# First raw-Bass version of the pre-LayerNorm graph layer: streamed statistics pass, similarity and adjacency build, degree normalisation, and a pipelined per-batch project and aggregate loop

A Trainium2 kernel in raw Bass, reviewed for correctness before it was run.

## The reference

~~~python
import numpy as np
import jax
import jax.numpy as jnp
def _softmax(x, axis=-1):
    return jax.nn.softmax(x, axis=axis)
def _gelu(x):
    return jax.nn.gelu(x, approximate=True)
def _silu(x):
    return jax.nn.silu(x)
def _sigmoid(x):
    return jax.nn.sigmoid(x)
def _layernorm(x, axis=-1, eps=1e-05):
    m = jnp.mean(x, axis=axis, keepdims=True)
    v = jnp.var(x, axis=axis, keepdims=True)
    return (x - m) / jnp.sqrt(v + eps)
def _scatter_add(tgt, idx, src, axis=0):
    return tgt.at[idx].add(src)
def _segment_sum(src, seg, n):
    return jax.ops.segment_sum(src, seg, n)
kernel_name = 'mk_adj_preln_d1_adj_r2_481446'
def setup_inputs(seed: int=0):
    np.random.seed(seed)
    _w = jnp.asarray
    def _rec_inputs():
        import jax
        import jax.numpy as jnp
        _gk = jax.random.key(seed)
        x = 7.22e-05 + 1 * jax.random.normal(jax.random.fold_in(_gk, 1), (64, 128, 1024), jnp.float32)
        _a = jax.random.bernoulli(jax.random.fold_in(_gk, 2), 0.125, (128, 128))
        _a = jnp.logical_or(_a, jnp.swapaxes(_a, -1, -2))
        _a = jnp.logical_or(_a, jnp.eye(128, dtype=bool))
        _af = _a.astype(jnp.float32)
        _af = _af * jax.random.uniform(jax.random.fold_in(_gk, 3), (128, 128), jnp.float32, 0.05, 0.27663)
        adj = _af
        return (x, adj)
    x, adj = _rec_inputs()
    def _L0_gnn_setup():
        import jax, jax.numpy as jnp
        import numpy as np
        N, B, T = (1024, 16, 128)
        key = jax.random.key(seed)
        k1, k2, k3, k4 = jax.random.split(key, 4)
        x = jax.random.normal(k1, (B, T, N), dtype=jnp.float32)
        weight = jax.random.normal(k2, (T, T), dtype=jnp.float32) * (1.0 / np.sqrt(T))
        bias = jax.random.normal(k3, (T,), dtype=jnp.float32) * 0.01
        u = jax.random.uniform(k4, (N * N, 2), dtype=jnp.float32, minval=1e-06, maxval=1.0 - 1e-06)
        gumbel = -jnp.log(-jnp.log(u))
        return {'x': x, 'weight': weight, 'bias': bias, 'gumbel': gumbel}
    _L0_gnn_all = _L0_gnn_setup()
    _L0_gnn_in = {k: v for k, v in _L0_gnn_all.items() if k in ('bias', 'gumbel')}
    del _L0_gnn_all
    return {'x': x, 'adj': adj, 'L0_gnn_bias': _L0_gnn_in['bias'], 'L0_gnn_gumbel': _L0_gnn_in['gumbel']}
def reference(x, adj, L0_gnn_bias, L0_gnn_gumbel):
    import jax
    import jax.numpy as jnp
    def _L0_gnn_ref(x, weight, bias, gumbel):
        import jax, jax.numpy as jnp
        import numpy as np
        N, B, T = (1024, 16, 128)
        xp = jnp.transpose(x, (2, 0, 1))
        n = xp.shape[0]
        xs = jax.lax.stop_gradient(xp)
        x_avg = xs.mean(axis=1)
        x_norm = x_avg / jnp.maximum(jnp.linalg.norm(x_avg, axis=-1, keepdims=True), 1e-12)
        sim = (x_norm @ x_norm.T + 1.0) * 0.5
        sim_flat = sim.reshape(-1)
        score0 = sim_flat + gumbel[:, 0]
        score1 = 1.0 - sim_flat + gumbel[:, 1]
        adj = (score0 > score1).astype(xp.dtype).reshape(n, n)
        adj_sym = jnp.clip(adj + adj.T, 0.0, 1.0)
        nmask = jnp.clip(adj_sym + jnp.eye(n, dtype=xp.dtype), 0.0, 1.0)
        common = nmask @ nmask.T
        max_common = common.max()
        valid = adj_sym * (common > 1.0).astype(xp.dtype) > 0
        struct = jnp.where(valid, common / max_common * common, 0.0)
        W = adj * struct
        deg = W.sum(axis=0)
        dinv = jnp.where(deg > 0, deg ** (-0.5), 0.0)
        Wn = dinv[:, None] * W * dinv[None, :]
        xw = jnp.einsum('nbt,to->nbo', xp, weight)
        out = jnp.einsum('sd,sbt->dbt', Wn, xw) + bias
        return jnp.transpose(out, (1, 2, 0))
    h = jnp.maximum(_layernorm(x, axis=-1), 0.0)
    x = x + _L0_gnn_ref(h, adj, L0_gnn_bias, L0_gnn_gumbel)
    return x
_drawn_inputs = setup_inputs
def setup_inputs(seed=0):
    import zlib
    import numpy as np
    out = dict(_drawn_inputs(seed))
    spreads = {}
    factors = {'L0_gnn_bias': 8.0, 'L0_gnn_gumbel': 3.781}
    for name, (base, spread) in spreads.items():
        noise = np.random.default_rng([zlib.crc32(name.encode()), seed]).standard_normal(out[name].shape)
        drawn = base * np.exp(spread * noise) if base else spread * noise
        out[name] = jnp.asarray(drawn.astype(out[name].dtype))
    for name, factor in factors.items():
        out[name] = (out[name] * factor).astype(out[name].dtype)
    return out
~~~

## The kernel

A first version; none has passed the check yet.

The kernel computes the whole residual graph layer on one core with hand-placed SBUF and PSUM and explicit semaphores. A first pass streams `x` through a four-slot ring, computes LayerNorm statistics and sums the ReLU output in PSUM. The adjacency, common-neighbour counts, edge weights and degrees are then built on chip. A second pass reloads `x` one batch at a time and runs the projection and aggregation as split float32r matmuls. The projection of batch b+1 is issued ahead of the aggregation of batch b, so all five engines overlap.

~~~python
from contextlib import ExitStack
import concourse.bass as bass
from concourse import mybir
ALU = mybir.AluOpType
ACT = mybir.ActivationFunctionType
F32 = mybir.dt.float32
F32R = mybir.dt.float32r
BF16 = mybir.dt.bfloat16
F16 = mybir.dt.float16
AX_X = mybir.AxisListType.X
RMAX = bass.bass_isa.ReduceOp.max
ds = bass.ds
EPS = 1e-5
NORM_MIN = 1e-12
DEG_MIN = 1e-6
def gnn_program(nc, x, weight, bias, gumbel, out):
    B, T, N = x.shape
    P = 128
    S = N // P
    H = N // 2
    G = 4
    RING = 4
    STEPS = B // G // RING
    CHUNKS_STEP = S // STEPS
    XB = 4
    assert T == P and B % (G * RING) == 0 and S % STEPS == 0 and CHUNKS_STEP == 2 and B % XB == 0
    x_btn = x.rearrange("b t n -> t b n")
    out_btn = out.rearrange("b t n -> t b n")
    gumbel_rows = gumbel.rearrange("(c p n) k -> p c n k", p=P, n=N)
    bias_col = bias.rearrange("(t a) -> t a", a=1)
    with ExitStack() as ctx:
        top = [16512]
        def place(offset, name, shape, dtype):
            return nc.alloc_sbuf_tensor_at(name, shape, dtype, offset=offset)
        def region(size):
            start = top[0]
            top[0] += size
            return start
        def keep(name, shape, dtype=F32):
            size = 1
            for s in shape[1:]:
                size *= s
            return place(region(-(-size * (2 if dtype in (BF16, F16) else 4) // 32) * 32), name, shape, dtype)
        def sem(name):
            return ctx.enter_context(nc.semaphore(name))
        ROW = 4 * N
        ident = keep("ident", [P, P])
        ident_bf = keep("ident_bf", [P, P], BF16)
        ones = keep("ones", [P, P])
        ones_r = keep("ones_r", [P, 2], F32R)
        zeros = keep("zeros", [P, H])
        w_in = keep("w_in", [P, P])
        w_hi = keep("w_hi", [P, P], F32R)
        w_lo = keep("w_lo", [P, P], F32R)
        bias_sb = keep("bias_sb", [P, 1])
        halves = keep("halves", [P, G, 2, 6])
        mean_var = keep("mean_var", [P, G, 2])
        var_eps = keep("var_eps", [P, G])
        waiting = keep("waiting", [P, 1])
        stdev = keep("stdev", [P, G])
        inv0 = keep("inv0", [P, G])
        newton_a = keep("newton_a", [P, G])
        newton_b = keep("newton_b", [P, G])
        newton_c = keep("newton_c", [P, G])
        rstd = keep("rstd", [P, B])
        shift = keep("shift", [P, B])
        col_v = keep("col_v", [P, S])
        col_sqrt = keep("col_sqrt", [P, S])
        col_inv = keep("col_inv", [P, S])
        col_a = keep("col_a", [P, S])
        col_b = keep("col_b", [P, S])
        col_c = keep("col_c", [P, S])
        inv_norm = keep("inv_norm", [P, S])
        degree = keep("degree", [P, S])
        has_edge = keep("has_edge", [P, S])
        dinv = keep("dinv", [P, S])
        dinv_out = keep("dinv_out", [P, S])
        self_common = keep("self_common", [P, S])
        all_common = keep("all_common", [P, S])
        max_common = keep("max_common", [P, 1])
        inv_max = keep("inv_max", [P, 1])
        a = region(RING * G * ROW)
        x1 = place(a, "x1", [P, RING, G, N], F32)
        W_hi = place(a, "W_hi", [P, S, N], F32R)
        W_lo = place(a + S * ROW, "W_lo", [P, S, N], F32R)
        b_ = region(S * ROW)
        noise = place(b_, "noise", [P, S, N], F32)
        y = place(b_, "y", [P, N], F32)
        y_hi = place(b_ + ROW, "y_hi", [P, 2, N], F32R)
        y_lo = place(b_ + 3 * ROW, "y_lo", [P, 2, N], F32R)
        scaled = place(b_ + 5 * ROW, "scaled", [P, 2, N], F32)
        c_ = region(4 * ROW)
        pairs = place(c_, "pairs", [P, 2, N, 2], F32)
        square = place(c_, "square", [P, 2, N], F32)
        edges_common = place(c_ + 2 * ROW, "edges_common", [P, 2, N], F16)
        adj = place(region(S * N * 2), "adj", [P, S, N], BF16)
        nmask = place(region(S * N * 2), "nmask", [P, S, N], BF16)
        x2 = place(region(XB * ROW), "x2", [P, XB, N], F32)
        h = place(region(ROW), "h", [P, N], F32)
        h_hi = place(region(ROW), "h_hi", [P, N], F32R)
        h_lo = place(region(ROW), "h_lo", [P, N], F32R)
        g_ = region(4 * ROW)
        avg = place(g_, "avg", [P, N], F32)
        avg_sq = place(g_ + ROW, "avg_sq", [P, N], F32)
        feats = place(g_ + 2 * ROW, "feats", [P, N], F32)
        result = place(g_, "result", [P, 2, N], F32)
        dinv_row = place(g_ + 2 * ROW, "dinv_row", [P, N], F32)
        diag = place(g_ + 3 * ROW, "diag", [P, S, P], F32)
        assert top[0] <= nc.sbuf_usable_end
        ps = ctx.enter_context(nc.psum_tensor("ps", [P, 4, N], F32))
        SUM, COLS, ROWS, Y = 0, 1, 2, 3
        consts_ready = sem("consts_ready")
        consts_zero = sem("consts_zero")
        params_in = sem("params_in")
        w_hi_ready = sem("w_hi_ready")
        w_lo_ready = sem("w_lo_ready")
        ones_r_ready = sem("ones_r_ready")
        x1_in = [sem(f"x1_in{k}") for k in range(RING)]
        pairs_in = [sem(f"pairs_in{k}") for k in range(2)]
        noise_made = sem("noise_made")
        halves_ready = sem("halves_ready")
        mean_var_ready = sem("mean_var_ready")
        var_eps_ready = sem("var_eps_ready")
        stdev_ready = sem("stdev_ready")
        newton_step = sem("newton_step")
        norm_ready = sem("norm_ready")
        h1_ready = sem("h1_ready")
        h1_summed = sem("h1_summed")
        sum_done = sem("sum_done")
        avg_ready = sem("avg_ready")
        avg_sq_ready = sem("avg_sq_ready")
        sumsq_done = sem("sumsq_done")
        col_v_ready = sem("col_v_ready")
        col_sqrt_ready = sem("col_sqrt_ready")
        col_step = sem("col_step")
        diag_ready = sem("diag_ready")
        row_done = sem("row_done")
        feats_ready = sem("feats_ready")
        sim_done = sem("sim_done")
        adj_ready = sem("adj_ready")
        sym_done = sem("sym_done")
        nmask_act = sem("nmask_act")
        nmask_dve = sem("nmask_dve")
        common_done = sem("common_done")
        self_ready = sem("self_ready")
        edges_all = sem("edges_all")
        edges_ready = sem("edges_ready")
        square_ready = sem("square_ready")
        W_hi_ready = sem("W_hi_ready")
        W_lo_ready = sem("W_lo_ready")
        deg_done = sem("deg_done")
        max_ready = sem("max_ready")
        dinv_ready = sem("dinv_ready")
        dinv_row_ready = sem("dinv_row_ready")
        x2_in = [sem(f"x2_in{k}") for k in range(XB)]
        h_ready = sem("h_ready")
        h_hi_ready = sem("h_hi_ready")
        h_lo_ready = sem("h_lo_ready")
        y_done = sem("y_done")
        y_ready = sem("y_ready")
        y_hi_ready = sem("y_hi_ready")
        y_lo_ready = sem("y_lo_ready")
        agg_done = sem("agg_done")
        scaled_ready = sem("scaled_ready")
        result_ready = sem("result_ready")
        result_stored = [sem(f"result_stored{k}") for k in range(2)]
        def rows(t):
            return t.rearrange("p (c n) -> p c n", n=P)
        block = ctx.enter_context(nc.Block())
        @block.sync
        def _(sp):
            def load_group(j, k):
                sp.dma_start(x1[:, k], x_btn[:, ds((j * RING + k) * G, G), :]).then_inc(x1_in[k], 16)
            def load_pairs(j, k):
                sp.dma_start(pairs[:, k], gumbel_rows[:, j * 2 + k]).then_inc(pairs_in[k], 16)
            for k in range(RING):
                load_group(0, k)
                if k == 0:
                    sp.dma_start(w_in[:], weight).then_inc(params_in, 16)
                    sp.dma_start(bias_sb[:], bias_col).then_inc(params_in, 16)
                if k % 2:
                    load_pairs(0, k // 2)
            with sp.Fori(1, STEPS) as j:
                for k in range(RING):
                    sp.wait_ge(h1_summed, (j - 1) * RING + k + 1)
                    load_group(j, k)
                    if k % 2:
                        sp.wait_ge(noise_made, (j - 1) * 2 + k // 2 + 1)
                        load_pairs(j, k // 2)
            for k in range(XB):
                sp.dma_start(x2[:, k], x_btn[:, k]).then_inc(x2_in[k], 16)
            def store(b, parity):
                sp.wait_ge(result_ready, b + 1)
                sp.dma_start(out_btn[:, ds(b, 1), :], result[:, parity:parity + 1]).then_inc(result_stored[parity], 16)
            with sp.Fori(0, B // XB - 1) as i:
                b = i * XB
                for k in range(XB):
                    store(b + k, k % 2)
                    sp.dma_start(x2[:, k:k + 1], x_btn[:, ds(b + k + XB, 1), :]).then_inc(x2_in[k], 16)
            for k in range(XB):
                store(B - XB + k, k % 2)
            for k in range(2):
                sp.wait_ge(result_stored[k], 16 * (B // 2 + 1))
        @block.gpsimd
        def _(pool):
            pool.memset(ident[:], 0.0).then_inc(consts_zero, 1)
            pool.memset(ones[:], 1.0).then_inc(consts_ready, 1)
            pool.memset(zeros[:], 0.0).then_inc(consts_ready, 1)
            pool.wait_ge(consts_zero, 1)
            pool.affine_select(out=ident[:], in_=ident[:], compare_op=ALU.not_equal, fill=1.0, base=0,
                               pattern=[[-1, P]], channel_multiplier=1).then_inc(consts_ready, 1)
            pool.wait_ge(consts_ready, 3)
            pool.tensor_copy(ident_bf[:], ident[:]).then_inc(consts_ready, 1)
            pool.wait_ge(params_in, 32)
            pool.wait_ge(w_hi_ready, 1)
            pool.tensor_tensor(w_lo[:], w_in[:], w_hi[:].bitcast(F32), ALU.subtract).then_inc(w_lo_ready, 1)
            with pool.Fori(0, STEPS) as j:
                for k in range(2):
                    pool.wait_ge(pairs_in[k], 16 * (j + 1))
                    pool.tensor_tensor(noise[:, ds(j * 2 + k, 1), :], pairs[:, k:k + 1, :, 1], pairs[:, k:k + 1, :, 0],
                                       ALU.subtract).then_inc(noise_made, 1)
            def low_h(b):
                pool.wait_ge(h_hi_ready, b + 1)
                if not (isinstance(b, int) and b == 0):
                    pool.wait_ge(y_done, b)
                pool.tensor_tensor(h_lo[:], h[:], h_hi[:].bitcast(F32), ALU.subtract).then_inc(h_lo_ready, 1)
            def low_y(b, parity):
                pool.wait_ge(y_hi_ready, b + 1)
                if not (isinstance(b, int) and b < 2):
                    pool.wait_ge(agg_done, b - 1)
                pool.tensor_tensor(y_lo[:, parity], y[:], y_hi[:, parity].bitcast(F32),
                                   ALU.subtract).then_inc(y_lo_ready, 1)
            for s in range(S):
                pool.wait_ge(W_hi_ready, s + 1)
                pool.tensor_tensor(W_lo[:, s], square[:, s % 2], W_hi[:, s].bitcast(F32),
                                   ALU.subtract).then_inc(W_lo_ready, 1)
            pool.wait_ge(self_ready, S)
            pool.partition_all_reduce(all_common[:], self_common[:], P, RMAX).then_inc(max_ready, 1)
            low_h(0)
            for b in range(3):
                low_h(b + 1)
                low_y(b, b % 2)
            with pool.Fori(0, B // XB - 1) as i:
                b = i * XB + 3
                for k in range(XB):
                    low_h(b + k + 1)
                    low_y(b + k, (3 + k) % 2)
            low_y(B - 1, (B - 1) % 2)
        @block.scalar
        def _(act):
            act.wait_ge(params_in, 32)
            act.copy(w_hi[:], w_in[:]).then_inc(w_hi_ready, 1)
            act.wait_ge(consts_ready, 1)
            act.copy(ones_r[:], ones[:, 0:2]).then_inc(ones_r_ready, 1)
            with act.Fori(0, STEPS) as j:
                for k in range(RING):
                    g = j * RING + k
                    act.wait_ge(var_eps_ready, g + 1)
                    act.activation(stdev[:], var_eps[:], ACT.Sqrt).then_inc(stdev_ready, 1)
                    act.wait_ge(norm_ready, g + 1)
                    for q in range(G):
                        act.activation(x1[:, k, q], x1[:, k, q], ACT.Relu, scale=rstd[:, ds(g * G + q, 1)],
                                       bias=shift[:, ds(g * G + q, 1)]).then_inc(h1_ready, 1)
            act.wait_ge(sum_done, 1)
            act.activation(avg_sq[:], ps[:, SUM], ACT.Square, scale=1.0 / B).then_inc(avg_sq_ready, 1)
            act.activation(avg[:], ps[:, SUM], ACT.Copy, scale=1.0 / B).then_inc(avg_ready, 1)
            act.wait_ge(col_v_ready, 1)
            act.activation(col_sqrt[:], col_v[:], ACT.Sqrt).then_inc(col_sqrt_ready, 1)
            for s in range(S):
                act.wait_ge(sym_done, s + 1)
                act.activation(nmask[:, s, 0:H], ps[:, 2 + s % 2, 0:H], ACT.Sign).then_inc(nmask_act, 1)
            for s in range(S):
                act.wait_ge(edges_ready, s + 1)
                if s >= 2:
                    act.wait_ge(W_lo_ready, s - 1)
                act.activation(square[:, s % 2], edges_common[:, s % 2], ACT.Square).then_inc(square_ready, 1)
                act.wait_ge(square_ready, s + 1)
                act.copy(W_hi[:, s], square[:, s % 2]).then_inc(W_hi_ready, 1)
            def high_h(b, slot, turn):
                act.wait_ge(x2_in[slot], 16 * (turn + 1))
                if not (isinstance(b, int) and b == 0):
                    act.wait_ge(h_lo_ready, b)
                act.activation(h[:], x2[:, slot], ACT.Relu, scale=rstd[:, ds(b, 1)],
                               bias=shift[:, ds(b, 1)]).then_inc(h_ready, 1)
                act.wait_ge(h_ready, b + 1)
                if not (isinstance(b, int) and b == 0):
                    act.wait_ge(y_done, b)
                act.copy(h_hi[:], h[:]).then_inc(h_hi_ready, 1)
            def high_y(b, parity):
                act.wait_ge(y_ready, b + 1)
                if not (isinstance(b, int) and b < 2):
                    act.wait_ge(agg_done, b - 1)
                act.copy(y_hi[:, parity], y[:]).then_inc(y_hi_ready, 1)
            high_h(0, 0, 0)
            act.wait_ge(col_v_ready, 2)
            act.activation(col_sqrt[:], col_v[:], ACT.Sqrt).then_inc(col_sqrt_ready, 1)
            act.wait_ge(row_done, 2)
            act.copy(dinv_row[:], ps[:, ROWS]).then_inc(dinv_row_ready, 1)
            for b in range(3):
                high_h(b + 1, b + 1, 0)
                high_y(b, b % 2)
            with act.Fori(1, B // XB) as i:
                for k in range(XB):
                    b = i * XB + k
                    high_h(b, k, i)
                    high_y(b - 1, (k + 1) % 2)
            high_y(B - 1, (B - 1) % 2)
        @block.vector
        def _(dve):
            def refine(v, root, inv, tmp, out_, sem_, n0):
                dve.reciprocal(inv, root).then_inc(sem_, 1)
                dve.wait_ge(sem_, n0 + 1)
                dve.tensor_tensor(tmp[0], inv, inv, ALU.mult).then_inc(sem_, 1)
                dve.wait_ge(sem_, n0 + 2)
                dve.tensor_tensor(tmp[1], tmp[0], v, ALU.mult).then_inc(sem_, 1)
                dve.wait_ge(sem_, n0 + 3)
                dve.tensor_scalar(tmp[2], tmp[1], -0.5, 1.5, ALU.mult, ALU.add).then_inc(sem_, 1)
                dve.wait_ge(sem_, n0 + 4)
                dve.tensor_tensor(out_, tmp[2], inv, ALU.mult).then_inc(sem_, 1)
                dve.wait_ge(sem_, n0 + 5)
            with dve.Fori(0, STEPS) as j:
                for k in range(RING):
                    g = j * RING + k
                    dve.wait_ge(x1_in[k], 16 * (j + 1))
                    for q in range(G):
                        for half in range(2):
                            dve.bn_stats(halves[:, q, half], x1[:, k, q, half * H:half * H + H]).then_inc(halves_ready, 1)
                    dve.wait_ge(halves_ready, (g + 1) * 2 * G)
                    dve.memset(waiting[:], 0.0)
                    for q in range(G):
                        dve.bn_aggr(mean_var[:, q], halves[:, q]).then_inc(mean_var_ready, 1)
                    dve.wait_ge(mean_var_ready, (g + 1) * G)
                    dve.tensor_scalar(var_eps[:], mean_var[:, :, 1], EPS, None, ALU.add).then_inc(var_eps_ready, 1)
                    dve.wait_ge(stdev_ready, g + 1)
                    refine(var_eps[:], stdev[:], inv0[:], (newton_a[:], newton_b[:], newton_c[:]),
                           rstd[:, ds(g * G, G)], newton_step, g * 5)
                    dve.scalar_tensor_tensor(out=shift[:, ds(g * G, G)], in0=mean_var[:, :, 0], scalar=-1.0,
                                             in1=rstd[:, ds(g * G, G)], op0=ALU.mult, op1=ALU.mult).then_inc(norm_ready, 1)
            dve.wait_ge(sumsq_done, 1)
            dve.tensor_scalar(col_v[:], ps[:, COLS, 0:S], NORM_MIN ** 2, None, ALU.max).then_inc(col_v_ready, 1)
            dve.wait_ge(col_sqrt_ready, 1)
            cols = (col_a[:], col_b[:], col_c[:])
            refine(col_v[:], col_sqrt[:], col_inv[:], cols, inv_norm[:], col_step, 0)
            ident_rows = ident[:].unsqueeze(1).to_broadcast([P, S, P])
            dve.wait_ge(consts_ready, 4)
            dve.tensor_tensor(diag[:], ident_rows, inv_norm[:].unsqueeze(2).to_broadcast([P, S, P]),
                              ALU.mult).then_inc(diag_ready, 1)
            dve.wait_ge(row_done, 1)
            dve.wait_ge(avg_ready, 1)
            dve.tensor_tensor(feats[:], avg[:], ps[:, ROWS], ALU.mult).then_inc(feats_ready, 1)
            dve.wait_ge(noise_made, S)
            for s in range(S):
                dve.wait_ge(sim_done, s + 1)
                dve.tensor_tensor(adj[:, s], ps[:, s % 2], noise[:, s], ALU.is_gt).then_inc(adj_ready, 1)
            for s in range(S):
                dve.wait_ge(sym_done, s + 1)
                dve.tensor_scalar(nmask[:, s, H:N], ps[:, 2 + s % 2, H:N], 1.0, None, ALU.min).then_inc(nmask_dve, 1)
            for s in range(S):
                node = slice(s * P, s * P + P)
                dve.wait_ge(common_done, s + 1)
                if s >= 2:
                    dve.wait_ge(square_ready, s - 1)
                dve.tensor_tensor(edges_common[:, s % 2], ps[:, s % 2], adj[:, s], ALU.mult).then_inc(edges_all, 1)
                dve.tensor_reduce(self_common[:, s:s + 1], ps[:, s % 2, node], AX_X, ALU.max).then_inc(self_ready, 1)
                dve.wait_ge(edges_all, s + 1)
                dve.scalar_tensor_tensor(out=edges_common[:, s % 2, node], in0=ps[:, s % 2, node], scalar=1.0,
                                         in1=edges_common[:, s % 2, node], op0=ALU.is_gt,
                                         op1=ALU.mult).then_inc(edges_ready, 1)
            dve.wait_ge(max_ready, 1)
            dve.tensor_reduce(max_common[:], all_common[:], AX_X, ALU.max).then_inc(col_step, 1)
            dve.wait_ge(col_step, 6)
            dve.reciprocal(inv_max[:], max_common[:]).then_inc(col_step, 1)
            dve.wait_ge(col_step, 7)
            dve.wait_ge(deg_done, 1)
            dve.tensor_scalar(degree[:], ps[:, COLS, 0:2 * S:2], inv_max[:, 0:1], None, ALU.mult).then_inc(col_step, 1)
            dve.wait_ge(col_step, 8)
            dve.tensor_scalar(col_v[:], degree[:], DEG_MIN, None, ALU.max).then_inc(col_v_ready, 1)
            dve.tensor_scalar(has_edge[:], degree[:], 0.0, None, ALU.is_gt).then_inc(col_step, 1)
            dve.wait_ge(col_sqrt_ready, 2)
            refine(col_v[:], col_sqrt[:], col_inv[:], cols, inv_norm[:], col_step, 9)
            dve.tensor_tensor(dinv[:], inv_norm[:], has_edge[:], ALU.mult).then_inc(dinv_ready, 1)
            dve.wait_ge(dinv_ready, 1)
            dve.tensor_scalar(dinv_out[:], dinv[:], inv_max[:, 0:1], None, ALU.mult).then_inc(dinv_ready, 1)
            dve.wait_ge(dinv_ready, 2)
            dve.tensor_tensor(diag[:], ident_rows, dinv_out[:].unsqueeze(2).to_broadcast([P, S, P]),
                              ALU.mult).then_inc(diag_ready, 1)
            dinv_rows = dinv[:].unsqueeze(2).to_broadcast([P, S, P])
            def scale_y(b):
                dve.wait_ge(y_done, b + 1)
                if not (isinstance(b, int) and b == 0):
                    dve.wait_ge(y_hi_ready, b)
                    dve.wait_ge(y_lo_ready, b)
                dve.tensor_tensor(rows(y[:]), rows(ps[:, Y]), dinv_rows, ALU.mult).then_inc(y_ready, 1)
            def finish(b, parity, slot, stored):
                dve.wait_ge(agg_done, b + 1)
                dve.tensor_tensor(scaled[:, parity], ps[:, parity], dinv_row[:], ALU.mult).then_inc(scaled_ready, 1)
                dve.wait_ge(scaled_ready, b + 1)
                dve.wait_ge(result_stored[parity], stored)
                dve.scalar_tensor_tensor(out=result[:, parity], in0=scaled[:, parity], scalar=bias_sb[:, 0:1],
                                         in1=x2[:, slot], op0=ALU.add, op1=ALU.add).then_inc(result_ready, 1)
            dve.nop().then_inc(result_stored[0], 16)
            dve.nop().then_inc(result_stored[1], 16)
            scale_y(0)
            dve.wait_ge(dinv_row_ready, 1)
            for b in range(3):
                scale_y(b + 1)
                finish(b, b % 2, b, 16 * (b // 2 + 1))
            with dve.Fori(1, B // XB) as i:
                for k in range(XB):
                    b = i * XB + k
                    scale_y(b)
                    finish(b - 1, (k + 1) % 2, (k - 1) % XB, 16 * (i * 2 + (k - 1) // 2 + 1))
            finish(B - 1, (B - 1) % 2, XB - 1, 16 * ((B - 1) // 2 + 1))
        @block.tensor
        def _(pe):
            pe.wait_ge(consts_ready, 4)
            for half in range(2):
                pe.matmul(ps[:, SUM, half * H:half * H + H], ident[:], zeros[:], start=True, stop=False)
            with pe.Fori(0, STEPS) as j:
                for k in range(RING):
                    for q in range(G):
                        pe.wait_ge(h1_ready, (j * RING + k) * G + q + 1)
                        for half in range(2):
                            mm = pe.matmul(ps[:, SUM, half * H:half * H + H], ident[:],
                                           x1[:, k, q, half * H:half * H + H], start=False, stop=False)
                    mm.then_inc(h1_summed, 1)
            for half in range(2):
                mm = pe.matmul(ps[:, SUM, half * H:half * H + H], ident[:], zeros[:], start=False, stop=True)
            mm.then_inc(sum_done, 1)
            pe.wait_ge(avg_sq_ready, 1)
            for s in range(S):
                mm = pe.matmul(ps[:, COLS, s:s + 1], avg_sq[:, s * P:s * P + P], ones[:, 0:1], start=True, stop=True)
            mm.then_inc(sumsq_done, 1)
            def spread_diag(n):
                pe.wait_ge(diag_ready, n)
                for half in range(2):
                    mm = pe.matmul(ps[:, ROWS, half * H:half * H + H], ones[:],
                                   diag[:, half * (S // 2):(half + 1) * (S // 2), :], start=True, stop=True)
                mm.then_inc(row_done, 1)
            spread_diag(1)
            pe.wait_ge(feats_ready, 1)
            for s in range(S):
                if s >= 2:
                    pe.wait_ge(adj_ready, s - 1)
                for half in range(2):
                    mm = pe.matmul(ps[:, s % 2, half * H:half * H + H], feats[:, s * P:s * P + P],
                                   feats[:, half * H:half * H + H], start=True, stop=True)
                mm.then_inc(sim_done, 1)
            pe.wait_ge(adj_ready, S)
            for s in range(S):
                if s >= 2:
                    pe.wait_ge(nmask_act, s - 1)
                    pe.wait_ge(nmask_dve, s - 1)
                for half in range(2):
                    bank = ps[:, 2 + s % 2, half * H:half * H + H]
                    mine = range(half * (S // 2), (half + 1) * (S // 2))
                    for d in mine:
                        block_d = bank[:, (d - mine[0]) * P:(d - mine[0] + 1) * P]
                        pe.matmul(block_d, adj[:, d, s * P:s * P + P], ident_bf[:], start=(d == mine[0]), stop=False)
                        if d == s:
                            pe.matmul(block_d, ident_bf[:], ident_bf[:], start=False, stop=False)
                    mm = pe.matmul(bank, ident_bf[:], adj[:, s, half * H:half * H + H], start=False, stop=True)
                mm.then_inc(sym_done, 1)
            pe.wait_ge(nmask_act, S)
            pe.wait_ge(nmask_dve, S)
            for s in range(S):
                if s >= 2:
                    pe.wait_ge(edges_ready, s - 1)
                    pe.wait_ge(self_ready, s - 1)
                for c in range(S):
                    for half in range(2):
                        mm = pe.matmul(ps[:, s % 2, half * H:half * H + H], nmask[:, c, s * P:s * P + P],
                                       nmask[:, c, half * H:half * H + H], start=(c == 0), stop=(c == S - 1))
                mm.then_inc(common_done, 1)
            def project(b):
                pe.wait_ge(h_hi_ready, b + 1)
                pe.wait_ge(h_lo_ready, b + 1)
                if not (isinstance(b, int) and b == 0):
                    pe.wait_ge(y_ready, b)
                for s in range(S):
                    node = slice(s * P, s * P + P)
                    pe.matmul(ps[:, Y, node], h_hi[:, node], w_hi[:], start=True, stop=False)
                    pe.matmul(ps[:, Y, node], h_hi[:, node], w_lo[:], start=False, stop=False)
                    mm = pe.matmul(ps[:, Y, node], h_lo[:, node], w_hi[:], start=False, stop=True)
                mm.then_inc(y_done, 1)
            def aggregate(b, parity):
                pe.wait_ge(y_hi_ready, b + 1)
                pe.wait_ge(y_lo_ready, b + 1)
                if not (isinstance(b, int) and b < 2):
                    pe.wait_ge(scaled_ready, b - 1)
                for s in range(S):
                    node = slice(s * P, s * P + P)
                    for y_part, W_part in ((y_hi, W_hi), (y_hi, W_lo), (y_lo, W_hi)):
                        for half in range(2):
                            mm = pe.matmul(ps[:, parity, half * H:half * H + H], y_part[:, parity, node],
                                           W_part[:, s, half * H:half * H + H],
                                           start=(s == 0 and y_part is y_hi and W_part is W_hi),
                                           stop=(s == S - 1 and y_part is y_lo))
                mm.then_inc(agg_done, 1)
            pe.wait_ge(w_lo_ready, 1)
            project(0)
            pe.wait_ge(W_hi_ready, S)
            pe.wait_ge(W_lo_ready, S)
            pe.wait_ge(ones_r_ready, 1)
            for s in range(S):
                for c in range(S):
                    for part in (W_hi, W_lo):
                        mm = pe.matmul(ps[:, COLS, 2 * s:2 * s + 2], part[:, c, s * P:s * P + P], ones_r[:],
                                       start=(c == 0 and part is W_hi), stop=(c == S - 1 and part is W_lo))
            mm.then_inc(deg_done, 1)
            spread_diag(2)
            project(1)
            pe.wait_ge(edges_ready, S)
            aggregate(0, 0)
            with pe.Fori(0, (B - 2) // 2) as i:
                b = i * 2 + 1
                for k in range(2):
                    project(b + k + 1)
                    aggregate(b + k, (1 + k) % 2)
            aggregate(B - 1, (B - 1) % 2)
_INS = ['x', 'adj', 'L0_gnn_bias', 'L0_gnn_gumbel']
_OUTS = [((64, 128, 1024), 'float32')]
def kernel(**inputs):
    import numpy as _np
    import concourse.bacc as _bacc
    from concourse import mybir as _mybir
    from concourse.bass_utils import run_bass_kernel_spmd as _run
    nc = _bacc.Bacc("TRN2", target_bir_lowering=False, num_devices=1)
    arrays, args = {}, []
    for name in _INS:
        a = _np.ascontiguousarray(inputs[name])
        arrays[f"in_{name}_dram"] = a
        args.append(nc.dram_tensor(f"in_{name}_dram", a.shape, _mybir.dt.from_np(a.dtype), kind="ExternalInput").ap())
    for i, (shape, dtype) in enumerate(_OUTS):
        dt = _mybir.dt.from_np(_np.dtype(dtype))
        args.append(nc.dram_tensor(f"out_{i}_dram", shape, dt, kind="ExternalOutput").ap())
    gnn_program(nc, *args)
    r = _run(nc, [arrays], core_ids=[0])
    got = tuple(r.results[0][f"out_{i}_dram"] for i in range(len(_OUTS)))
    return got[0]
~~~

## The check

The check is the build for the chip, then a run in the instruction-level simulator with its race detector on. The run must end, and the outputs must be finite and agree with the reference within bounds. The ways it can end:

A. it passes
B. a data race: two accesses to the same memory (SBUF, PSUM or DRAM) that nothing orders, a PSUM bank conflict among them
C. a semaphore race: a wait that different increments can meet, or an increment or clear that is not ordered with a wait and can change what the wait sees
D. deadlock or hang: instructions wait on each other for ever, whether the build finds the cycle, the simulator stops, or the run times out
E. NaN or inf turns up in an output or on the way
F. wrong values: finite, but they differ from the reference by more than the check allows
G. a read of memory that was never written or still holds another tile's data, or an access out of bounds
H. the build refuses the kernel: no space, an operand or instruction that the hardware rules do not allow, or a check of the builder such as low-precision accumulation
I. the chip stops the program with an error

## The review, before the run

**Space.** The small tensors take 6368 bytes and the large regions 192512. Starting from 16512, `top` ends at 215392, under 224 KiB (229376). `ps` is 16 KiB per partition, all eight banks.

**First pass.**
- x1 slot k is reloaded after `h1_summed >= (j-1)*RING+k+1`. That increment follows the last PE read of the group, and the DVE and ACT accesses precede it.
- `pairs` slots wait on `noise_made`, which totals 8 and matches `dve.wait_ge(noise_made, S)`.
- `newton_step` advances 5 per group, matching `g * 5`.
- `params_in` is awaited only at its full 32. DVE's `bias_sb` read is ordered through ACT.
- `consts_ready >= 1` relies on Pool completing its memsets in order, which holds.

**Aliases.**
- `W_hi`/`W_lo` over `x1`: ACT waits `sum_done`, and Pool follows `W_hi_ready`.
- `square`/`edges_common` over `pairs`: ordered by `noise_made`.
- `y`, `y_hi`, `y_lo`, `scaled` over `noise`: they follow DVE's compares.
- `dinv_row` over `feats`: ACT waits `row_done` 2, later on PE than the similarity matmuls.
- `result` over `avg`/`avg_sq`: DVE's read of `avg` is covered by `feats_ready` and then `sim_done`, and `avg_sq` is covered by `sumsq_done`.

**PSUM.**
- In the symmetric build only the first block in each bank has `start`. Later blocks find clear bits and overwrite, and the row matmul then adds.
- In `project` and the degree sums each group closes before the next `start` in its bank. The Trainium skill's PSUM page says `start` clears bits, not data, so finished columns survive.
- The two nmask halves are in different banks, so ACT and DVE do not collide.
- `project` waits `y_ready`; `aggregate` waits `scaled_ready, b - 1`.
- Rewriting the `COLS` banks after common chunk 7 is safe through `W_hi_ready` 8, which follows `edges_ready` 8.

**Second pass.**
- ACT covers `high_h` 0..63 and `high_y` 0..63. Pool and DVE cover the same ranges.
- PE's 31 trips project 2..63 and aggregate 1..62, with the ends peeled.
- The parities and `(k - 1) % XB` slots agree.
- `x2` is reloaded after `result_ready`, so both ReLU and the residual have read it.
- `finish(63)` waits 512, which is the nop's 16 plus 31 stores. SP's last wait is 528, the nop plus 32 stores.
- No cycle: `project(b+1)` needs `scale_y(b)`, which needs `project(b)`, the hi/lo split of b-1 and, from b = 2 on, `finish(b-2)` ahead of it on DVE.
- The normalisation chain (`deg_done`, `col_v_ready` 2, `col_sqrt_ready` 2, `diag_ready` 2, `row_done` 2) is also acyclic. `col_step` runs 5, 6, 7, 8, 9, 14, as its waits expect.

**Mathematics.**
- score0 > score1 reduces to cos > g1 − g0, which is what the code compares.
- An off-diagonal edge always has at least two common neighbours, so testing `> 1` only in the diagonal block is enough.
- The maximum of `common` lies on its diagonal, so reducing each own block suffices.
- Counts up to 1024 are exact in F16, and their squares up to 2^20 are exact in fp32.
- `inv_max` enters through `degree` and `dinv_out`, as the reference requires.
- The hi/lo split drops only the lo×lo term.
- About 0.03 compare flips are expected in a million entries, and one flip changes little.

**Doubtful places.**
- `gumbel_rows[:, j * 2 + k]` indexes with a loop register where other dynamic accesses use `ds(..., 1)`. A builder that takes only `ds` would refuse it.
- `dve.nop().then_inc(result_stored[0], 16)` seeds a semaphore that DMAs also raise. The Trainium skill's DMA page asks for a dedicated semaphore that is zero at first DMA use. The order itself is sound: `store(0)` follows `result_ready` 1, which follows the seeded wait, so only the nop can meet it.
- `diag[:, half * (S // 2):...]` is a 3-D moving operand for a 2-D output with the same 512 elements.
- The positional order in `tensor_reduce(..., AX_X, ALU.max)` cannot be confirmed from the text.

The seeded `result_stored` pair and the register index deserve the least trust. The register index is a question of what the builder accepts; no ordering or arithmetic fault was found.

A 0.56, B 0.08, C 0.06, D 0.04, E 0.01, F 0.06, G 0.02, H 0.16, I 0.01

Forecast: A

## The result

The version passed the check.

## Why

The version built, ran to the end, raised no race and agreed with the reference. No run with a part left out is shown, so the reasons below come from reading the code. Each "slip" is an inference and was not run.

**Result buffers.** `dve.nop().then_inc(result_stored[0], 16)` and its twin seed each semaphore with 16. `finish(b)` waits for `16 * (b // 2 + 1)`: 16 for b = 0 and 1, 32 for b = 2, 512 for b = 63. `store(b)` is issued only after `result_ready` reaches b + 1, so at each of these waits every store counted has to be complete. The last wait on SP is 16 × 33 = 528, the seed plus 32 stores. In the loop, `(k - 1) // 2` gives -1 at k = 0, so b - 1 = 4i - 1 waits for 32i, which is correct. With 16 less in the wait, `result` could be rewritten under a store in flight. Without the seed, `finish(0)` would wait for a store that itself waits for `finish(0)`.

**PSUM accumulation bits.** The symmetric build sets `start=(d == mine[0])`, once per bank. The later blocks find clear bits and overwrite. The closing row matmul with `start=False` then finds all bits set and adds. With `start=True` on every block, on the chip the last block's start would clear the bits of the earlier three, and the row matmul would replace their transposed part. In `project` and the degree sums each group is closed before the next start in its bank, and a start clears bits, not data.

**Bank reuse.** The degree sums write columns 0 to 15 of `ps[:, COLS]`, in the first of the two banks that held common chunk 7. Of DVE's three reads of that chunk, the `tensor_tensor` alone touches this bank, and `W_hi_ready` 8 covers it through `edges_ready`. The own block, columns 896 to 1023, lies in the second bank, which `aggregate(1, 1)` rewrites. The `tensor_reduce` there is covered too: Pool passes `pool.wait_ge(self_ready, S)` before `low_h(0)`, and PE runs `project(0)`, which waits for `h_lo_ready`, before the degree matmuls. ACT and DVE make `nmask` from different halves, hence different banks.

**Second-pass pipeline.**
- `h` waits for `h_lo_ready` b.
- `h_hi` and `h_lo` wait for `y_done` b.
- `y` waits for `y_hi_ready` and `y_lo_ready` b.
- The `y_hi` and `y_lo` halves wait for `agg_done` b - 1.
- The output banks wait for `scaled_ready` b - 1.

Dropping `pe.wait_ge(y_ready, b)` would let `project` overwrite `ps[:, Y]` while DVE reads it. All engines cover batches 0 to 63. PE's 31 trips project 2 to 63 and aggregate 1 to 62, with the ends peeled.

**No cycle.** `project(b+1)` waits for the split of `h` for b + 1 and for `scale_y(b)`. `scale_y(b)` waits for `project(b)` and the split of b - 1, and from b = 2 on it stands after `finish(b - 2)` on DVE, which needs `aggregate(b - 2)`, issued on PE before `project(b)`. The reload of an `x2` slot waits for `result_ready` of the batch four back, not for that batch's store to land.

**Mathematics.** The comparison reduces to cosine > g1 - g0, as coded. An off-diagonal edge has both its ends in common, so the `> 1` test matters only on the diagonal. The largest count lies on the diagonal too. `inv_max` enters the degree and the output scale once each.

**Builder questions.** The pass settles that the register index in `gumbel_rows[:, j * 2 + k]`, the seeded semaphore, the 3-D moving operand and the positional arguments of `tensor_reduce` are accepted.

**Not settled.** The error margin is not shown. Neither is the number of adjacency entries that differ, nor whether plain float32r without the hi/lo split would have been enough. Speed is not shown.

## On a chip

The Trainium skill's DMA page asks that a DMA semaphore be dedicated and 0 at first DMA use, while this code seeds `result_stored` with 16 from DVE; the simulator accepted that, and a chip run is not shown. How float32r rounds on the chip in the hi/lo split, and so how close the output comes to the reference there, also stays open; nothing shown settles it. The adjacency does not depend on that split: its similarity matmuls take fp32 operands.

## The review in hindsight

The forecast was right. What decided it was counting the waits with real numbers: `finish(63)` against 512, the last SP wait against 528, `col_step` through 5 to 14, and the 31 PE trips against the peeled ends. The PSUM argument for the symmetric build, that only the first block of each bank has `start` there, closed the other large risk.

One order was stated briefly. The review calls the rewrite of the `COLS` banks safe "through `W_hi_ready` 8, which follows `edges_ready` 8". For the degree sums that is right: they write the first of the two banks, and the one read of chunk 7 there is the `tensor_tensor`, which `edges_all` orders before `edges_ready`. The `tensor_reduce` of chunk 7 reads the second bank and signals through `self_ready`, which that line does not name. The code orders it before `aggregate(1, 1)` rewrites that bank: Pool waits for `self_ready` 8 before `low_h(0)`, and `project(0)` stands before the degree matmuls on PE.

The 0.16 on a refusal by the builder rested mainly on the register index and on forms the text could not confirm. It was reasonable doubt, and the build has answered it. The figure of about 0.03 compare flips was given without its working, and the run does not confirm it.

## What to carry to other kernels

When a buffer's semaphore is seeded so that its first users pass, write out the wait for the first, second and last use against the seed plus the completions. Check too that no later increment can fill the count at the wait in place of a counted one. Where DMAs raise the semaphore, the DMA page's rule of 0 at first use speaks against a seed; leaving the wait out for the first users avoids it. When several matmul groups share a PSUM bank, mark which one has `start` and recall that it clears the bits of the whole bank in the quadrants it writes: finished data survive, but an unfinished sum would be overwritten. Before a bank is reused, list every reader and find a wait that covers each, including those that signal through another semaphore.
